# A change to a kernel

A Trainium2 kernel in raw Bass. Each change is traced through the code before it is run; then its result is given, and at the end why.

## The inputs

From the reference program:

~~~python
kernel_name = 'mk_adaln_d1_jaxref_r8_9aa6c8'
~~~

The reference program's inputs, by name, type and shape:

~~~text
L0_attn_u: float32 [4, 512, 256]
L0_attn_W_in: float32 [4640, 256]
L0_attn_conv_w: float32 [4352, 1, 4]
L0_attn_conv_b: float32 [4352]
L0_attn_z_bias: float32 [256]
L0_attn_D: float32 [32]
L0_attn_W_out: float32 [256, 256]
L0_ffn_W1: float32 [1024, 256]
L0_ffn_W2: float32 [256, 1024]
L0_ffn_W3: float32 [1024, 256]
L0_c: float32 [4, 256]
L0_wmod: float32 [256, 1536]
~~~

## The kernel

This version passes the check below. Parts that the changes do not touch are left out, as marked.

~~~python
from contextlib import ExitStack
import concourse.bass as bass
from concourse import mybir
F32 = mybir.dt.float32
F32R = mybir.dt.float32r
BF16 = mybir.dt.bfloat16
ALU = mybir.AluOpType
ACT = mybir.ActivationFunctionType
P = 128
B, L, D = 4, 512, 256
NH, HD, NS = 32, 8, 64
HID = 1024
TAPS = 4
KT = D // P
CH = L // P
TT = B * CH
JH = 4
NG = NH // JH
GT = 4
# ... lines 20 to 24 left out
EPS = 1e-5
# ... lines 26 to 29 left out
V0 = [0, 3, 5]
NV = 6
ORDER = (1, 0, 3, 2)
PLACE = [ORDER.index(t) for t in range(GT)]
def adaln_ssm_ffn_kernel(nc, u, w_bc, w_x, w_a, w_z, conv, d_rows, z_bias, w_out, w13, w2, c_t, wmod,
                         consts, out, sums_d, gates_d):
    with ExitStack() as ctx:
        def sb(name, shape, dt, where=ctx):
            return where.enter_context(nc.sbuf_tensor(name, shape, dt))
        def sem(name):
            return ctx.enter_context(nc.semaphore(name))
        ps = ctx.enter_context(nc.psum_tensor("ps", [P, 8, BANK], F32))
# ... lines 42 to 45 left out
        ident, triu, strict, ones, hadamard = (cst[:, i, :] for i in range(5))
# ... lines 47 to 50 left out
        d_ch = sb("d_ch", [P, KT], F32)
# ... lines 52 to 61 stand in the diff
        xn2 = sb("xn2", [P, CH, D], F32)
        reg_a = ExitStack()
        wmod_sb = sb("wmod_sb", [P, KT, 6 * D], F32, reg_a)
        u_sb = sb("u_sb", [P, TT, D], F32, reg_a)
        xn = sb("xn", [P, 2, CH, D], F32, reg_a)
        wx_raw = sb("wx_raw", [P, 2, KT, P], F32, reg_a)
        wx_hi = sb("wx_hi", [P, 2, KT, P], F32R, reg_a)
        wx_lo = sb("wx_lo", [P, 2, KT, P], F32R, reg_a)
        h32 = sb("h32", [P, 2, KT, L], F32, reg_a)
        reg_a.close()
        e_rows = u_sb[:, TT - 2:TT, :].rearrange("p t d -> p (t d)")
# ... lines 73 to 77 left out
        sums = sb("sums", [P, JH, L], F32, reg_b)
# ... lines 79 to 83 left out
        c_silu = sb("c_silu", [P, KT, B], F32, reg_b)
        p_tok = sb("p_tok", [P, TT, NH], F32, reg_b)
        dec = sb("dec", [P, NV, B, NH], F32, reg_b)
        conv_sb = sb("conv_sb", [P, NG * GT + 2, TAPS + 1], F32, reg_b)
        cw_act = sb("cw_act", [P, GT, 2], F32, reg_b)
        cw_dve = sb("cw_dve", [P, GT, 3], F32, reg_b)
        p_slot = sb("p_slot", [P, TT, JH], F32, reg_b)
# ... lines 91 to 102 stand in the diff
        xds = sb("xds", [P, 2, NV, GC], F32, reg_b)
# ... lines 104 to 109 left out
        xt = sb("xt", [P, KT, L], F32)
# ... lines 111 to 113 left out
        hid_lo = sb("hid_lo", [P, NM, L], F32R)
# ... lines 115 to 120 stand in the diff
        y_d = nc.dram_tensor("y_parts", (B * NG * P, L), F32).ap()
        x_d = nc.dram_tensor("x_channels", (B * KT * P, L), F32).ap()
        e_d = nc.dram_tensor("decay_rows", (B * NH, L), F32).ap()
        names = """
# ... lines 125 to 132 stand in the diff
        eps2 rs2 xn2_done lnT2 h32b_done h2hi_done h2lo_done up_mm silu_done hid_done hhi2 hlo2 down_mm out_mul
        x2_done st_x0 st_x1 e_rows st_e st_y0 st_y1 ld_y0 ld_y1 ld_rows y_scaled ysum y_x
# ... lines 135 to 138 left out
        def _(sp):
            def load(dst, src, name):
                sp.dma_start(dst, src).then_inc(s[name], 16)
            u_b = u.rearrange("(b c p) d -> b p c d", b=B, p=P)
            out_b = out.rearrange("(b c p) d -> b p c d", b=B, p=P)
            load(c_sb[:], c_t, "ld_c")
# ... lines 145 to 154 stand in the diff
            load(wmod_sb[:, :, 2 * D:], wmod[:, :, 2 * D:], "ld_wmod2")
            for kt in range(KT):
                heads = d_rows[0:1, kt * 16:(kt + 1) * 16].rearrange("o (h x) -> (o h) x", x=1).unsqueeze(1)
                load(d_ch[:, kt:kt + 1], heads.to_broadcast([16, HD, 1]), "ld_d")
            load(wz_raw[:], w_z, "ld_wz")
# ... lines 160 to 175 stand in the diff
                    sp.wait_ge(s["exp_done"], 4 * q + j - 3)
                row = sums_d[bass.ds(b * NH + g * JH + j, 1), :]
                sp.dma_start(sums[:, j, :], row.to_broadcast([P, L])).then_inc(s[f"ld_sum{j}"], 16)
            def store_y(g, b):
                sp.wait_ge(s["yt_ev"], g * B + b + 1)
                sp.dma_start(y_d[bass.ds((b * NG + g) * P, P), :], yt_sb[:, b % 2, :]).then_inc(s[f"st_y{b % 2}"], 16)
            def step(g, b, gr):
                for j in range(3):
                    load_sum(g, b, j)
                if gr is not None:
                    store_y(gr, (b - 2) % B)
                load_sum(g, b, 3)
# ... lines 188 to 196 left out
            def load_group(g):
                sp.wait_ge(s["w_split"], g * (2 * GT))
# ... lines 199 to 217 stand in the diff
                    if b == 1:
# ... lines 219 to 222 left out
            load(stage[:, 0:NM * D], w2, "ld_w2")
# ... lines 224 to 230 stand in the diff
            load_rows(0)
            sp.wait_ge(s["bfly"], 6)
            sp.wait_ge(s["st_y0"], 16 * ((NG - 1) * B // 2 - 1))
# ... lines 234 to 236 left out
            sp.wait_ge(s["st_y0"], 16 * ((NG - 1) * B // 2 + 1))
            load_y(0, 1)
            step(NG - 1, B - 1, NG - 1)
            sp.wait_ge(s["proj2"], NG * B)
# ... lines 241 to 267 left out
        def _(pe):
            mm = nc.tensor.matmul
            def split_mm(o, w_hi, w_lo, x_hi, x_lo, first, last):
                mm(o, w_hi, x_hi, start=first, stop=False)
                mm(o, w_hi, x_lo, start=False, stop=False)
                return mm(o, w_lo, x_hi, start=False, stop=last)
            def modulation(kinds, bank):
                pe.wait_ge(s["c_silu_done"], 1)
                for k, kind in enumerate(kinds):
                    for m in range(KT):
                        o = ps[:, bank, (2 * k + m) * B:(2 * k + m + 1) * B]
                        for kt in range(KT):
                            i = mm(o, wmod_sb[:, kt, kind * D + m * P:kind * D + (m + 1) * P], c_silu[:, kt, :],
                                   start=(kt == 0), stop=(kt == KT - 1))
                i.then_inc(s["mod_mm"], 1)
            def norm_transposes(b):
                pe.wait_ge(s["xn_done"], CH * (b + 1))
                if b:
                    pe.wait_ge(s["h32_done"], KT * b)
                for c in range(CH):
                    for kt in range(KT):
                        i = nc.tensor.transpose(ps[:, 2 + kt, c * P:(c + 1) * P],
# ... lines 290 to 333 stand in the diff
                for kt in range(KT):
                    i = split_mm(ps[:, PROJ_BANK[t], :], wg_hi[:, t, kt, :], wg_lo[:, t, kt, :],
# ... lines 336 to 373 stand in the diff
                    pe.wait_ge(s["bt_ev"], 2 * q + p)
                if not first and p == 0:
# ... lines 376 to 380 left out
            def scores(q, b, p, first):
                pe.wait_ge(s[f"taps{p}"], 3 * q + 3)
                pe.wait_ge(s[f"taps{2 + p}"], 3 * q + 3)
# ... lines 384 to 390 stand in the diff
                        for a in range(2):
# ... lines 392 to 398 left out
            def states(q, b):
# ... lines 400 to 402 left out
                for p in range(2):
                    for c in range(CH - 1):
                        n = CH - 1 - c
                        for a in range(2):
# ... lines 407 to 409 left out
                            i = mm(o, b_tok[:, p, c * P + NS * a:c * P + NS * (a + 1)],
                                   xds[:, b % 2, V0[c]:V0[c] + n, HD * j:HD * (j + 1)],
                                   start=(c == 0), stop=(c == CH - 2), skip_group_check=True)
                            if p and c == CH - 2:
# ... lines 414 to 420 stand in the diff
                        p, a = divmod(j, 2)
                        mm(ps[QD * j:QD * j + YW, 7, c * P:(c + 1) * P], st_sb[:, p, a, c - 1, :],
# ... lines 423 to 450 left out
            def step(g, b, gq, gr):
                bq, br = (b - 1) % B, (b - 2) % B
                q = gq * B + bq
                r = gr * B + br if gr is not None else None
                first = r is None
                proj(g, b, 1)
                if r is not None:
                    states(r, br)
                    scores(r, br, 1, False)
                b_transposes(q, bq, 0, first)
                proj(g, b, 0)
                proj(g, b, 3)
                proj(g, b, 2)
                if r is not None:
                    inter(r, br, isinstance(r, int) and r == 0)
# ... lines 466 to 484 stand in the diff
                step(0, b, gq=0, gr=(None if b == 1 else 0))
            with pe.Fori(1, NG) as g:
# ... lines 487 to 564 left out
        def _(act):
            af = nc.scalar.activation
            act.wait_ge(s["ld_c"], 16)
            af(c_exp[:], c_sb[:], ACT.Exp, scale=-1.0).then_inc(s["c_exp_done"], 1)
            def h_parts(b):
                act.wait_ge(s["lnT_mm"], b + 1)
                for kt in range(KT):
# ... lines 572 to 612 stand in the diff
                    if t == 1:
                        act.wait_ge(s["score"], 8 * (n - 1))
                    elif t:
                        act.wait_ge(s["intra"], JH * (n - 1))
                act.wait_ge(s[f"proj{t}"], n + 1)
# ... lines 618 to 636 stand in the diff
            def decays(q, b, j, first):
                act.wait_ge(s["masked"], 4 * q + j + 1)
                if not first:
                    act.wait_ge(s["mixed"], 2 * q + j // 2 - 1)
                for c in range(CH):
                    i = af(decay[:, j, c * P:(c + 1) * P], sums[:, j, c * P:(c + 1) * P], ACT.Exp, scale=-1.0,
                           bias=p_slot[:, b * CH + c, j:j + 1])
                i.then_inc(s["exp_done"], 1)
            def state_copies(r):
                act.wait_ge(s["state"], 2 * r + 2)
                for a in range(2):
                    own = slice(NS * a, NS * (a + 1))
                    src = ps[own, 6, 3 * P:3 * P + 48].rearrange("n (p t w) -> n p t w", p=2, t=3)
                    nc.scalar.copy(st_sb[own, :, a, :, HD:2 * HD], src).then_inc(s["st_copy"], 1)
            def y_evacuate(r, half, before):
# ... lines 652 to 654 left out
                nc.scalar.copy(yt_sb[:, half, :], ps[:, 7, :]).then_inc(s["yt_ev"], 1)
            def w2_upper(n):
# ... lines 657 to 662 stand in the diff
                r = gr * B + (b - 2) % B if gr is not None else None
                if b == 0:
                    act.wait_ge(s["tap_a2"], g * B)
                    nc.scalar.copy(cw_act[:], conv_sb[:, bass.ds(g * GT, GT), TAPS - 1:TAPS + 1]).then_inc(s["cwa"], 1)
                if b == 1:
                    if not (isinstance(g, int) and g == 0):
                        act.wait_ge(s["exp_done"], g * 4 * B)
                    nc.scalar.copy(p_slot[:], p_tok[:, :, bass.ds(g * JH, JH)]).then_inc(s["p_sl"], 1)
# ... lines 671 to 707 stand in the diff
                for b in range(B):
                    step(g, b, gq=(g - 1 if b == 0 else g), gr=(g - 1 if b < 2 else g))
            last, r = NG * B - 1, NG * B - 2
            def silu_gate(b):
                for zt in range(2):
# ... lines 713 to 715 left out
                    af(sz[:, zt, :], ps[:, (4 if b else 0) + zt, :], ACT.Silu, bias=zb_sb[:, zt:zt + 1]).then_inc(s["silu_z"], 1)
# ... lines 717 to 762 left out
        def _(dve):
# ... lines 764 to 769 stand in the diff
            nc.vector.reciprocal(c_exp[:], c_exp[:]).then_inc(s["c_rec"], 1)
            dve.wait_ge(s["c_rec"], 1)
            tt(c_silu[:], c_sb[:], c_exp[:], ALU.mult).then_inc(s["c_silu_done"], 1)
            dve.wait_ge(s["c_silu_done"], 1)
# ... lines 774 to 791 stand in the diff
            def statistics1(b):
                dve.wait_ge(s[f"ld_u{b}"], 16)
                statistics(u_sb[:, b * CH:(b + 1) * CH, :], b, norm1_names)
            def normalise1(b):
# ... lines 796 to 815 stand in the diff
                nc.vector.tensor_copy(shift[:, n], mod[:, 0]).then_inc(s["mod_ev"], 1)
                ts(scale1[:, n], mod[:, 1], 1.0, None, ALU.add).then_inc(s["mod_ev"], 1)
# ... lines 818 to 851 stand in the diff
                if not first:
                    dve.wait_ge(s["intra"], JH * q)
                tt(mix[:, 2 * p:2 * p + 2, :], ps[:, 2:4, :], decay[:, 2 * p:2 * p + 2, :],
                   ALU.mult).then_inc(s["mixed"], 1)
            def tap(g, b, t, k):
                n = g * B + b
                if k == 0:
                    dve.wait_ge(s[f"tap_a{t}"], n + 1)
                else:
                    dve.wait_ge(s[f"taps{t}"], 3 * n + k)
                d = k + 1
# ... lines 863 to 871 stand in the diff
                h = w2_hi[:, 2 * n:2 * n + 2, :].rearrange("p m d -> p (m d)")
                tt(w, ps[:, 4 + n % 2, :], h.bitcast(F32), ALU.subtract).then_inc(s["w2_split"], 1)
            def y_scale(b, kt):
                dve.wait_ge(s["ld_rows"], 32 * KT * (b + 1))
                dve.wait_ge(s[f"ld_y{kt}"], 32 * (b + 1))
                tt(yo[:, kt, :], yo[:, kt, :], ee[:, kt, :], ALU.mult).then_inc(s["y_scaled"], 1)
# ... lines 878 to 887 left out
            def step(g, b, gq, first=False, front=False):
                q = gq * B + (b - 1) % B
                if b == 0:
                    dve.wait_ge(s["taps2"], g * (3 * B))
                    nc.vector.tensor_copy(cw_dve[:], conv_sb[:, bass.ds(g * GT, GT), 0:3]).then_inc(s["cwd"], 1)
# ... lines 893 to 897 left out
                tap(g, b, 1, 1)
# ... lines 899 to 904 stand in the diff
                tap(g, b, 3, 0)
# ... lines 906 to 911 left out
                tap(g, b, 3, 2)
# ... lines 913 to 923 stand in the diff
# ... lines 924 to 1016 left out
        def _(pool):
            gp = nc.gpsimd
            def await_unit(name, value):
# ... lines 1020 to 1028 stand in the diff
            def split_tile(g, t):
                n = (g * GT + PLACE[t]) * 2
                gp.tensor_copy(wg_hi[:, t], wg_raw[:, t]).then_inc(s["w_split"], 1)
                await_unit("w_split", n + 1)
# ... lines 1033 to 1057 stand in the diff
                    k = CH - 1 - c
# ... lines 1059 to 1062 left out
                    gp.tensor_tensor(o4, x4, d4, ALU.mult).then_inc(s["xds_done"], 1)
            def own_x(g, n, b, early):
# ... lines 1065 to 1067 left out
                gp.tensor_copy(xs[:, b % 2, :, :, 0:HD], x.rearrange("p c (j e) -> p c j e", j=JH)).then_inc(s["xs_done"], 1)
# ... lines 1069 to 1084 left out
            def step(g, b, split=False, ffn_tile=None, front=False):
                n = g * B + b
                early = isinstance(n, int) and n < 2
                if split:
                    await_unit("ld_wg", (g + 2) * 16)
                    split_after(g, b, 1)
                if front:
                    y_scale(0, 0)
                mask(n, 0)
                if split:
                    split_after(g, b, 0)
                mask(n, 1)
                scale_by_decays(g, n, b, early)
                if front:
                    y_add(0, 0)
                if split:
                    split_after(g, b, 3)
                    split_after(g, b, 2)
                mask(n, 2)
                own_x(g, n, b, early)
                if front:
                    y_scale(0, 1)
                    y_add(0, 1)
# ... lines 1108 to 1116 stand in the diff
                    pool.wait_ge(s["ld_w13"], 16)
                    pool.wait_ge(s["xp_mm"], 2 * B)
# ... lines 1119 to 1125 stand in the diff
                gp.tensor_tensor(lo, raw, hi.bitcast(F32), ALU.subtract).then_inc(s["w13_split"], 1)
# ... lines 1127 to 1130 left out
            def butterfly(k):
                w = 1 << k
                src = half[k % 2].rearrange("p (n e w d) -> p n e (w d)", e=2, w=w, d=D)
                dst = half[1 - k % 2].rearrange("p (n e w d) -> p n e (w d)", e=2, w=w, d=D)
# ... lines 1135 to 1166 left out
    taps = np.concatenate([conv_w, f["L0_attn_conv_b"][:, None]], axis=1)
# ... lines 1168 to 1207 left out
    args.append(nc.dram_tensor("gate_rows", (B, 2 * D), _mybir.dt.float32).ap())
# ... lines 1209 to 1211 left out
~~~

## The check

Each version is built for the chip and then run in the instruction-level simulator with its race detector on. The run must end, and the outputs must be finite and agree with the reference within bounds. A version can fail by a data race, a semaphore race, a deadlock, NaN or inf, wrong values, a read of memory that it has not written, or a refusal by the build. The simulator fills memory that was never written with NaN and refuses most reads of bytes that still belong to an earlier tile. The race detector takes semaphore waits and drains, with what follows from them, as order. Queue order serves between TensorE's matmuls and transposes, except in the row-tile case below; on another engine it does not order a compute instruction's write after an earlier compute instruction's read, whatever the distance. It also counts as data races, when nothing orders them, two engines on one PSUM bank and 32-partition quadrant, reads included; two matmuls from different row tiles of one tiling mode into one bank and quadrant; and two Pool instructions in which different Q7 cores both read or both write the same 16 partitions, the cores being counted from each operand's start partition. A wait on an engine's compute instruction covers its earlier compute instructions. Most reads of SBUF or PSUM bytes last written under another tensor's name are refused, padding included.

## Change 1, to the kernel above

~~~diff
--- before.py
+++ after.py
@@ -52,10 +52,11 @@
         gates = sb("gates", [P, B, 2, D], F32)
         shift = sb("shift", [P, 2, KT, B], F32)
         scale1 = sb("scale1", [P, 2, KT, B], F32)
-        stats = sb("stats", [P, CH, 6], F32)
-        meanvar = sb("meanvar", [P, CH, 2], F32)
-        vareps = sb("vareps", [P, CH], F32)
-        rstd = sb("rstd", [P, CH], F32)
+        stats = sb("stats", [P, 2, CH, 6], F32)
+        meanvar = sb("meanvar", [P, 2, CH, 2], F32)
+        vareps = sb("vareps", [P, 2, CH], F32)
+        rstd = sb("rstd", [P, 2, CH], F32)
+        totals = sb("totals", [P, NV], F32)
         minus_half = sb("minus_half", [P, CH], F32)
         stage = sb("stage", [P, 2 * NM * D], F32)
         ee = sb("ee", [P, KT, L], F32)
@@ -91,12 +92,14 @@
         acc = sb("acc", [P, 2, GT, L], F32, reg_b)
         decay = sb("decay", [P, JH, L], F32, reg_b)
         reg_c = ExitStack()
-        a_abs = sb("a_abs", [P, TT * NH], F32, reg_c)
-        a_exp = sb("a_exp", [P, TT * NH], F32, reg_c)
+        a_work = sb("a_work", [P, 2 * L], F32, reg_c)
+        a_abs, a_exp = (a_work[:, i * L:(i + 1) * L] for i in range(2))
+        dec_t = a_work[:, 0:NV * P].rearrange("p (v l) -> p v l", v=NV)
         sums_t = sb("sums_t", [P, L], F32, reg_c)
         wa_sb = sb("wa_sb", [P, KT, NH], F32, reg_c)
-        sp_a = sb("sp_a", [P, B, CH, NH], F32, reg_c)
+        sp_a = sb("sp_a", [P, L], F32, reg_c)
         wz_raw = sb("wz_raw", [P, 2, KT, P], F32, reg_c)
+        reset = sb("reset", [P, L], F32, reg_c)
         reg_c.close()
         mix = sb("mix", [P, JH, L], F32, reg_b)
         b_tok = sb("b_tok", [P, 2, 3 * P], F32, reg_b)
@@ -115,6 +118,7 @@
         h32b = sb("h32b", [P, KT, L], F32)
         h2_hi = sb("h2_hi", [P, KT, L], F32R)
         h2_lo = sb("h2_lo", [P, KT, L], F32R)
+        zeros = sums[:, 2, 0:L // 2].bitcast(BF16)
         yi = stage[:, 0:KT * L].rearrange("p (k l) -> p k l", k=KT)
         yo = stage[:, KT * L:2 * KT * L].rearrange("p (k l) -> p k l", k=KT)
         gb_out = stage[:, 2 * KT * L:2 * KT * L + 2 * D].rearrange("p (n c d) -> p n c d", n=2, c=1)
@@ -125,8 +129,8 @@
         ld_c ld_wmod ld_wmod2 ld_u0 ld_u1 ld_u2 ld_u3 ld_cst ld_wx ld_wa ld_conv ld_sum0 ld_sum1 ld_sum2 ld_sum3
         st_sums ld_d ld_wg ld_wz ld_zb ld_wo ld_w13 ld_w2 ld_res st_out c_exp_done c_one c_rec c_silu_done
         mod_mm mod_ev gate_mm gate_abs gate_sign gate_ev st_gates ld_gates bnst bnag eps1 rs half_set xn_done
-        lnT_mm h32_done hhi_done hlo_done wx_split wz_split xp_mm xtap xtaps xT_mm xtok_ev a_mm abs_done
-        aexp_done aln_done sp_done ptok_mm dk_mm dec_done p_copy sumsT_mm sumsT_ev st_zero w_split cwa
+        lnT_mm h32_done hhi_done hlo_done wx_split wz_split xp_mm xtap xtaps0 xtaps1 xT_mm xtok_ev a_mm abs_done
+        aexp_done aln_done sp_done totals ptok_mm dk_mm decT_done dec_done zero_set reset_set p_copy sums_done st_zero w_split cwa
         cwd p_sl pool_waits dve_waits pe_waits proj0 proj1 proj2 proj3 tap_a0 tap_a1 tap_a2 tap_a3 taps0 taps1
         taps2 taps3 bt bt_ev exp_done score mixed state st_copy masked xds_done xs_done intra yt_ev xs_zero
         w13_hi_done w13_split bfly w2_mm w2_hi_done w2_split z_mm silu_z gated oproj res_mul x1_done bn2 ag2
@@ -145,10 +149,10 @@
             load(u_sb[:, 0:CH, :], u_b[0], "ld_u0")
             load(cst[:], consts, "ld_cst")
             load(wmod_sb[:, :, 0:2 * D], wmod[:, :, 0:2 * D], "ld_wmod")
+            load(u_sb[:, CH:2 * CH, :], u_b[1], "ld_u1")
             load(wx_raw[:], w_x, "ld_wx")
-            load(u_sb[:, CH:2 * CH, :], u_b[1], "ld_u1")
+            load(u_sb[:, 2 * CH:3 * CH, :], u_b[2], "ld_u2")
             load(wa_sb[:], w_a, "ld_wa")
-            load(u_sb[:, 2 * CH:3 * CH, :], u_b[2], "ld_u2")
             load(conv_sb[:], conv, "ld_conv")
             load(u_sb[:, 3 * CH:, :], u_b[3], "ld_u3")
             load(wg_raw[:], w_bc[0], "ld_wg")
@@ -160,16 +164,17 @@
             load(zb_sb[:], z_bias, "ld_zb")
             load(wo_sb[:], w_out, "ld_wo")
             load(stage[:], w13, "ld_w13")
-            for b in range(B):
+            def store_x(b):
                 for t in range(KT):
                     n = KT * b + t
-                    sp.wait_ge(s["xtaps"], 3 * (n + 1))
+                    sp.wait_ge(s[f"xtaps{t}"], 3 * (b + 1))
                     sp.dma_start(x_d[n * P:(n + 1) * P, :], acc[:, n // GT, n % GT, :]).then_inc(s[f"st_x{n // GT}"], 16)
-            sp.wait_ge(s["sumsT_ev"], 1)
-            for c in range(CH):
-                sp.dma_start(sums_d.rearrange("(b h) (c l) -> c h b l", b=B, c=CH)[c],
-                             sums_t[c * NH:(c + 1) * NH, :].rearrange("h (b l) -> h b l", b=B)).then_inc(s["st_sums"], 16)
-            sp.wait_ge(s["st_sums"], 16 * CH)
+            store_x(0)
+            store_x(1)
+            sp.wait_ge(s["sums_done"], 1)
+            sp.dma_start(sums_d, sums_t[:]).then_inc(s["st_sums"], 16)
+            sp.wait_ge(s["st_sums"], 16)
+            sp.wait_ge(s["hlo_done"], KT * B)
             def load_sum(g, b, j, first=False):
                 q = g * B + b
                 if not first:
@@ -199,19 +204,20 @@
                 sp.dma_start(wg_raw[:], w_bc[bass.ds(g, 1)].rearrange("a p t k m -> p (a t) k m")).then_inc(s["ld_wg"], 16)
             for j in range(JH):
                 load_sum(0, 0, j, first=True)
+            store_x(2)
+            store_x(3)
             load_group(1)
+            step(0, 1, None)
             sp.wait_ge(s["e_rows"], 1)
-            for c in range(CH):
-                sp.dma_start(e_d.rearrange("(b h) (c l) -> c h b l", b=B, c=CH)[c],
-                             e_rows[c * NH:(c + 1) * NH, :].rearrange("h (b l) -> h b l", b=B)).then_inc(s["st_e"], 16)
+            sp.dma_start(e_d, e_rows).then_inc(s["st_e"], 16)
             sp.wait_ge(s["gate_ev"], 1)
             sp.dma_start(gates_d, xn[0:B, 0, 0:2, :].rearrange("b k d -> b (k d)")).then_inc(s["st_gates"], 16)
             sp.wait_ge(s["st_gates"], 16)
             for b in range(B):
                 sp.dma_start(gates[:, b].rearrange("p k d -> p (k d)"),
                              gates_d[b:b + 1, :].to_broadcast([P, 2 * D])).then_inc(s["ld_gates"], 16)
-            for b in range(1, B):
-                step(0, b, 0 if b > 1 else None)
+            for b in range(2, B):
+                step(0, b, 0)
             def group(g):
                 for b in range(B):
                     step(g, b, (g - 1 if b < 2 else g))
@@ -224,7 +230,7 @@
             group(GW)
             with sp.Fori(GW + 1, NG - 1) as g:
                 group(g)
-            sp.wait_ge(s["st_e"], 16 * CH)
+            sp.wait_ge(s["st_e"], 16)
             sp.wait_ge(s["st_x0"], 16 * GT)
             sp.wait_ge(s["st_x1"], 16 * GT)
             sp.wait_ge(s["w_split"], NG * 2 * GT)
@@ -290,44 +296,63 @@
                                                 xn[:, b % 2, c, kt * P:(kt + 1) * P], ident)
                 i.then_inc(s["lnT_mm"], 1)
             def gate_rows():
-                pe.wait_ge(s["h32_done"], KT * B)
+                pe.wait_ge(s["dec_done"], 2)
+                pe.wait_ge(s["ld_wmod2"], 16)
                 for k, kind in enumerate((2, 5)):
                     for kt in range(KT):
-                        i = mm(ps[0:B, 2, k * D:(k + 1) * D], c_silu[:, kt, :],
+                        i = mm(ps[0:B, 7, k * D:(k + 1) * D], c_silu[:, kt, :],
                                wmod_sb[:, kt, kind * D:(kind + 1) * D], start=(kt == 0), stop=(kt == KT - 1))
                 i.then_inc(s["gate_mm"], 1)
             def x_project(b):
                 pe.wait_ge(s["hlo_done"], KT * (b + 1))
                 for xt in range(2):
-                    n = 2 * b + xt
-                    if n >= 2:
-                        pe.wait_ge(s["xtaps"], 3 * (n - 1))
+                    if b >= 2:
+                        pe.wait_ge(s[f"xtaps{xt}"], 3 * (b - 1))
                     for kt in range(KT):
-                        i = split_mm(ps[:, xt, :], wx_hi[:, xt, kt, :], wx_lo[:, xt, kt, :],
+                        i = split_mm(ps[:, GT * (b % 2) + xt, :], wx_hi[:, xt, kt, :], wx_lo[:, xt, kt, :],
                                      ht_hi[:, kt, b * L:(b + 1) * L], ht_lo[:, kt, b * L:(b + 1) * L],
                                      kt == 0, kt == KT - 1)
                     i.then_inc(s["xp_mm"], 1)
-            def a_project(b):
-                pe.wait_ge(s["h32_done"], KT * (b + 1))
-                for c in range(CH):
-                    t = b * CH + c
-                    for kt in range(KT):
-                        i = mm(ps[:, 6, t * NH:(t + 1) * NH], h32[:, b % 2, kt, c * P:(c + 1) * P], wa_sb[:, kt, :],
-                               start=(kt == 0), stop=(kt == KT - 1))
-                i.then_inc(s["a_mm"], 1)
+            def a_project(b0):
+                pe.wait_ge(s["h32_done"], KT * (b0 + 2))
+                for kt in range(KT):
+                    for b in (b0, b0 + 1):
+                        i = mm(ps[b * NH:(b + 1) * NH, 6, :], wa_sb[:, kt, :], h32[:, b % 2, kt, :],
+                               start=(kt == 0), stop=(kt == KT - 1), skip_group_check=True)
+                        if kt == KT - 1:
+                            i.then_inc(s["a_mm"], 1)
             def x_transposes(b):
                 for xt in range(2):
                     n = 2 * b + xt
-                    pe.wait_ge(s["xtaps"], 3 * (n + 1))
+                    pe.wait_ge(s[f"xtaps{xt}"], 3 * (b + 1))
                     if n >= 2:
                         pe.wait_ge(s["xtok_ev"], n - 1)
+                    else:
+                        pe.wait_ge(s["h32_done"], KT * B)
                     for c in range(CH):
-                        i = nc.tensor.transpose(ps[:, 4 + xt, c * P:(c + 1) * P],
+                        i = nc.tensor.transpose(ps[:, 2 + xt, c * P:(c + 1) * P],
                                                 acc[:, n // GT, n % GT, c * P:(c + 1) * P], ident)
                     i.then_inc(s["xT_mm"], 1)
+            def p_transposes():
+                pe.wait_ge(s["sums_done"], 1)
+                for c in range(CH):
+                    i = nc.tensor.transpose(ps[:, 7, c * P:(c + 1) * P], sums_t[:, c * P:(c + 1) * P], ident)
+                i.then_inc(s["ptok_mm"], 1)
+            def decay_transposes():
+                pe.wait_ge(s["sp_done"], 1)
+                pe.wait_ge(s["p_copy"], 1)
+                pe.wait_ge(s["decT_done"], NV)
+                for v in range(NV):
+                    i = nc.tensor.transpose(ps[:, 6 + v // 4, (v % 4) * P:(v % 4 + 1) * P], dec_t[:, v, :], ident)
+                i.then_inc(s["dk_mm"], 1)
+            def warm(n):
+                for k in range(n):
+                    mm(ps[:, 5, :], zeros[:, 0:P], zeros[:], start=True, stop=True)
             def proj(g, b, t):
                 n = g * B + b
-                if not (isinstance(n, int) and n == 0):
+                if isinstance(n, int) and n == 0:
+                    pe.wait_ge(s[f"xtaps{t % 2}"], 3 * (3 + t // 2))
+                else:
                     pe.wait_ge(s[f"taps{t}"], 3 * n)
                 if b == 0:
                     pe.wait_ge(s["w_split"], (g * GT + PLACE[t]) * 2 + 2)
@@ -336,38 +361,39 @@
                                  ht_hi[:, kt, b * L:(b + 1) * L], ht_lo[:, kt, b * L:(b + 1) * L],
                                  kt == 0, kt == KT - 1)
                 i.then_inc(s[f"proj{t}"], 1)
+            pe.wait_ge(s["zero_set"], 1)
+            warm(20)
+            pe.wait_ge(s["ld_wmod"], 16)
+            modulation((0, 1), 0)
             pe.wait_ge(s["ld_cst"], 16)
             norm_transposes(0)
-            pe.wait_ge(s["ld_wmod"], 16)
-            modulation((0, 1), 0)
+            warm(8)
+            norm_transposes(1)
+            norm_transposes(2)
+            pe.wait_ge(s["ld_wa"], 16)
+            a_project(0)
             pe.wait_ge(s["mod_ev"], 2)
             pe.wait_ge(s["wx_split"], 2)
-            pe.wait_ge(s["ld_wa"], 16)
-            for b in range(B):
-                if b + 1 < B:
-                    norm_transposes(b + 1)
-                a_project(b)
-                x_project(b)
-                if b:
-                    x_transposes(b - 1)
-            x_transposes(B - 1)
-            pe.wait_ge(s["xtaps"], 3 * 2 * B)
-            proj(0, 0, 1)
+            x_project(0)
+            norm_transposes(3)
+            x_project(1)
+            a_project(2)
+            x_project(2)
+            x_transposes(0)
+            x_project(3)
             pe.wait_ge(s["ld_wmod2"], 16)
             modulation((3, 4), 7)
-            pe.wait_ge(s["sp_done"], 1)
+            x_transposes(1)
             pe.wait_ge(s["mod_ev"], 4)
-            mm(ps[:, 7, :], triu, sp_a[:].rearrange("p b c h -> p (b c h)"), start=True,
-               stop=True).then_inc(s["ptok_mm"], 1)
-            pe.wait_ge(s["xtok_ev"], 2 * B)
-            for c in range(CH - 1):
-                for t in range(CH - 1 - c):
-                    v = V0[c] + t
-                    o = ps[:, 4 + v // 3, (v % 3) * B * NH:(v % 3 + 1) * B * NH]
-                    i = mm(o, strict, sp_a[:, :, c, :], start=True, stop=(t == 0))
-                    for k in range(t):
-                        i = mm(o, ones, sp_a[:, :, c + 1 + k, :], start=False, stop=(k == t - 1))
-            i.then_inc(s["dk_mm"], 1)
+            p_transposes()
+            proj(0, 0, 1)
+            proj(0, 0, 0)
+            x_transposes(2)
+            decay_transposes()
+            proj(0, 0, 3)
+            proj(0, 0, 2)
+            x_transposes(3)
+            gate_rows()
             def b_transposes(q, b, p, first):
                 pe.wait_ge(s[f"taps{p}"], 3 * q + 3)
                 if not first or p:
@@ -384,7 +410,7 @@
                 if not first or p:
                     pe.wait_ge(s["mixed"], 2 * q + p)
                 else:
-                    pe.wait_ge(s["gate_ev"], 1)
+                    pe.wait_ge(s["xtok_ev"], 2 * B)
                 pe.sem_inc(s["pe_waits"], 1)
                 for c in range(CH):
                     for h in range(2):
@@ -414,7 +440,9 @@
                                 i.then_inc(s["state"], 1)
             def inter(q, b, first):
                 pe.wait_ge(s["st_copy"], 2 * q + 2)
-                if not first:
+                if first:
+                    pe.wait_ge(s["gate_ev"], 1)
+                else:
                     pe.wait_ge(s["yt_ev"], q)
                 for c in range(1, CH):
                     for j in range(JH):
@@ -466,19 +494,6 @@
                     intra(r, br)
                 scores(q, bq, 0, first)
                 b_transposes(q, bq, 1, first)
-            pe.wait_ge(s["p_copy"], 1)
-            for b in range(B):
-                i = nc.tensor.transpose(ps[:, 6, b * P:(b + 1) * P],
-                                        p_tok[:, b * CH:(b + 1) * CH, :].rearrange("p c h -> p (c h)"), ident)
-            i.then_inc(s["sumsT_mm"], 1)
-            proj(0, 0, 0)
-            gate_rows()
-            pe.wait_ge(s["dec_done"], 1)
-            proj(0, 0, 3)
-            proj(0, 0, 2)
-            pe.wait_ge(s["sumsT_ev"], 1)
-            pe.wait_ge(s["dec_done"], 1)
-            pe.wait_ge(s["p_copy"], 1)
             pe.wait_ge(s["st_zero"], 1)
             pe.wait_ge(s["xs_zero"], 1)
             for b in range(1, B):
@@ -572,41 +587,44 @@
                     n = KT * b + kt
                     if b >= 2:
                         act.wait_ge(s["hlo_done"], n - 3)
-                        act.wait_ge(s["a_mm"], b - 1)
+                        act.wait_ge(s["a_mm"], 2)
                     af(h32[:, b % 2, kt, :], ps[:, 2 + kt, :], ACT.Identity, bias=shift[:, 0, kt, b:b + 1],
                        scale=scale1[:, 0, kt, b:b + 1]).then_inc(s["h32_done"], 1)
                 for kt in range(KT):
                     act.wait_ge(s["h32_done"], KT * b + kt + 1)
                     nc.scalar.copy(ht_hi[:, kt, b * L:(b + 1) * L], h32[:, b % 2, kt, :]).then_inc(s["hhi_done"], 1)
-            def x_tap(b):
-                for xt in range(2):
-                    n = 2 * b + xt
-                    act.wait_ge(s["xp_mm"], n + 1)
-                    w = conv_sb[:, NG * GT + xt, :]
-                    af(acc[:, n // GT, n % GT, :], ps[:, xt, :], ACT.Identity, bias=w[:, TAPS:TAPS + 1],
-                       scale=w[:, TAPS - 1:TAPS]).then_inc(s["xtap"], 1)
+            def x_tap(b, xt):
+                n = 2 * b + xt
+                act.wait_ge(s["xp_mm"], n + 1)
+                w = conv_sb[:, NG * GT + xt, :]
+                af(acc[:, n // GT, n % GT, :], ps[:, GT * (b % 2) + xt, :], ACT.Identity, bias=w[:, TAPS:TAPS + 1],
+                   scale=w[:, TAPS - 1:TAPS]).then_inc(s["xtap"], 1)
             def x_evacuate(b):
                 for xt in range(2):
                     n = 2 * b + xt
                     act.wait_ge(s["xT_mm"], n + 1)
                     nc.scalar.copy(x_tok[:, b * CH:(b + 1) * CH, xt * P:(xt + 1) * P],
-                                   ps[:, 4 + xt, :].rearrange("p (c m) -> p c m", c=CH)).then_inc(s["xtok_ev"], 1)
+                                   ps[:, 2 + xt, :].rearrange("p (c m) -> p c m", c=CH)).then_inc(s["xtok_ev"], 1)
             act.wait_ge(s["mod_ev"], 2)
+            h_parts(0)
+            h_parts(1)
             act.wait_ge(s["ld_conv"], 16)
-            h_parts(0)
-            for b in range(B):
-                if b + 1 < B:
-                    h_parts(b + 1)
-                x_tap(b)
-                if b:
-                    x_evacuate(b - 1)
+            h_parts(2)
+            x_tap(0, 0)
+            x_tap(0, 1)
+            h_parts(3)
+            x_tap(1, 0)
+            x_tap(1, 1)
             act.wait_ge(s["a_mm"], B)
-            af(a_abs[:], ps[:, 6, :], ACT.Abs).then_inc(s["abs_done"], 1)
+            af(a_abs, ps[:, 6, :], ACT.Abs).then_inc(s["abs_done"], 1)
             act.wait_ge(s["abs_done"], 1)
-            af(a_exp[:], a_abs[:], ACT.Exp, scale=-1.0).then_inc(s["aexp_done"], 1)
+            af(a_exp, a_abs, ACT.Exp, scale=-1.0).then_inc(s["aexp_done"], 1)
+            x_tap(2, 0)
             act.wait_ge(s["aexp_done"], 1)
-            af(a_exp[:], a_exp[:], ACT.Ln, bias=1.0).then_inc(s["aln_done"], 1)
-            x_evacuate(B - 1)
+            af(a_exp, a_exp, ACT.Ln, bias=1.0).then_inc(s["aln_done"], 1)
+            x_tap(2, 1)
+            x_evacuate(0)
+            x_tap(3, 0)
             def last_tap(g, b, t):
                 n = g * B + b
                 if not (isinstance(n, int) and n < 2):
@@ -618,19 +636,28 @@
                 af(acc[:, b % 2, t, :], ps[:, PROJ_BANK[t], :], ACT.Identity, bias=cw_act[:, t, 1:2],
                    scale=cw_act[:, t, 0:1]).then_inc(s[f"tap_a{t}"], 1)
             nc.scalar.copy(cw_act[:], conv_sb[:, 0:GT, TAPS - 1:TAPS + 1]).then_inc(s["cwa"], 1)
-            act.wait_ge(s["xT_mm"], 2 * B)
+            act.wait_ge(s["sums_done"], 1)
+            for c in range(CH - 1):
+                for v in range(V0[c], V0[c] + CH - 1 - c):
+                    act.wait_ge(s["totals"], c + 1)
+                    af(dec_t[:, v, :], sums_t[:, c * P:(c + 1) * P], ACT.Exp,
+                       bias=totals[:, v:v + 1]).then_inc(s["decT_done"], 1)
+            x_tap(3, 1)
+            x_evacuate(1)
             act.wait_ge(s["cwa"], 1)
             act.wait_ge(s["st_x0"], 16 * GT)
+            act.wait_ge(s["xT_mm"], GT)
             last_tap(0, 0, 1)
+            last_tap(0, 0, 0)
+            x_evacuate(2)
             act.wait_ge(s["dk_mm"], 1)
-            for k in range(2):
-                i = af(dec[:, 3 * k:3 * k + 3, :, :].rearrange("p v b h -> p (v b h)"), ps[:, 4 + k, 0:3 * B * NH],
-                       ACT.Exp, scale=-1.0)
-            i.then_inc(s["dec_done"], 1)
-            act.wait_ge(s["sumsT_mm"], 1)
-            nc.scalar.copy(sums_t[:], ps[:, 6, :]).then_inc(s["sumsT_ev"], 1)
+            nc.scalar.copy(dec[:, 0:4].rearrange("p v b h -> p (v b h)"), ps[:, 6, :]).then_inc(s["dec_done"], 1)
+            nc.scalar.copy(dec[:, 4:6].rearrange("p v b h -> p (v b h)"), ps[:, 7, 0:2 * P]).then_inc(s["dec_done"], 1)
+            last_tap(0, 0, 3)
+            last_tap(0, 0, 2)
+            x_evacuate(3)
             act.wait_ge(s["xn_done"], CH * B)
-            af(e_rows, ps[:, 6, :], ACT.Exp, scale=-1.0).then_inc(s["e_rows"], 1)
+            af(e_rows, sums_t[:], ACT.Exp, scale=-1.0).then_inc(s["e_rows"], 1)
             def b_evacuate(q, p):
                 act.wait_ge(s["bt"], 2 * q + p + 1)
                 nc.scalar.copy(b_tok[:, p, :], ps[:, 6, 0:3 * P]).then_inc(s["bt_ev"], 1)
@@ -657,6 +684,10 @@
                 act.wait_ge(s["w2_mm"], n + 1)
                 nc.scalar.copy(w2_hi[:, 2 * n:2 * n + 2, :].rearrange("p m d -> p (m d)"),
                                ps[:, 4 + n % 2, :]).then_inc(s["w2_hi_done"], 1)
+            def gate_size():
+                act.wait_ge(s["gate_mm"], 1)
+                act.wait_ge(s["lnT_mm"], B)
+                af(xn[0:B, 0, 0:2, :].rearrange("b k d -> b (k d)"), ps[0:B, 7, :], ACT.Abs).then_inc(s["gate_abs"], 1)
             def step(g, b, gq, gr, first=False):
                 bq = (b - 1) % B
                 q = gq * B + bq
@@ -671,37 +702,27 @@
                     act.wait_ge(s["p_sl"], g + 1)
                 if r is not None:
                     state_copies(r)
-                if not first:
-                    decays(q, bq, 0, first)
-                    decays(q, bq, 1, first)
+                decays(q, bq, 0, first)
+                decays(q, bq, 1, first)
                 if b == 0:
                     act.wait_ge(s["cwa"], g + 1)
                 last_tap(g, b, 1)
+                last_tap(g, b, 0)
+                decays(q, bq, 2, first)
                 if first:
-                    b_evacuate(q, 0)
-                last_tap(g, b, 0)
-                if first:
-                    decays(q, bq, 0, first)
-                    decays(q, bq, 1, first)
-                decays(q, bq, 2, first)
-                if not first:
-                    b_evacuate(q, 0)
+                    gate_size()
+                b_evacuate(q, 0)
                 last_tap(g, b, 3)
                 last_tap(g, b, 2)
                 if r is not None:
                     y_evacuate(r, b % 2, gr * 2 + (b - 2) % B // 2)
                 b_evacuate(q, 1)
                 decays(q, bq, 3, first)
-            last_tap(0, 0, 0)
-            act.wait_ge(s["gate_mm"], 1)
-            act.wait_ge(s["lnT_mm"], B)
-            af(xn[0:B, 0, 0:2, :].rearrange("b k d -> b (k d)"), ps[0:B, 2, :], ACT.Abs).then_inc(s["gate_abs"], 1)
-            last_tap(0, 0, 3)
-            last_tap(0, 0, 2)
             act.wait_ge(s["st_x1"], 16 * GT)
             act.wait_ge(s["wz_split"], 2)
-            act.wait_ge(s["st_sums"], 16 * CH)
+            act.wait_ge(s["st_sums"], 16)
             act.wait_ge(s["st_zero"], 1)
+            act.wait_ge(s["p_copy"], 1)
             for b in range(1, B):
                 step(0, b, gq=0, gr=(None if b == 1 else 0), first=(b == 1))
             with act.Fori(1, NG) as g:
@@ -764,6 +785,7 @@
             ts = nc.vector.tensor_scalar
             tt = nc.vector.tensor_tensor
             stt = nc.vector.scalar_tensor_tensor
+            nc.vector.memset(sums[:, 2, 0:L // 2], 0.0).then_inc(s["zero_set"], 1)
             dve.wait_ge(s["c_exp_done"], 1)
             ts(c_exp[:], c_exp[:], 1.0, None, ALU.add).then_inc(s["c_one"], 1)
             dve.wait_ge(s["c_one"], 1)
@@ -774,18 +796,18 @@
             def statistics(src, n, names):
                 st, ag, ep, rs, done = names
                 for c in range(CH):
-                    nc.vector.bn_stats(stats[:, c, :], src[:, c, :]).then_inc(s[st], 1)
+                    nc.vector.bn_stats(stats[:, n % 2, c, :], src[:, c, :]).then_inc(s[st], 1)
                 for c in range(CH):
                     dve.wait_ge(s[st], n * CH + c + 1)
                     dve.sem_inc(s["dve_waits"], 1)
-                    nc.vector.bn_aggr(meanvar[:, c, :], stats[:, c, :]).then_inc(s[ag], 1)
+                    nc.vector.bn_aggr(meanvar[:, n % 2, c, :], stats[:, n % 2, c, :]).then_inc(s[ag], 1)
                 dve.wait_ge(s[ag], n * CH + CH)
-                ts(vareps[:], meanvar[:, :, 1], EPS, None, ALU.add).then_inc(s[ep], 1)
+                ts(vareps[:, n % 2], meanvar[:, n % 2, :, 1], EPS, None, ALU.add).then_inc(s[ep], 1)
             def normalise(src, dst, n, names):
                 st, ag, ep, rs, done = names
                 dve.wait_ge(s[rs], n + 1)
                 for c in range(CH):
-                    ts(dst[:, c, :], src[:, c, :], meanvar[:, c, 0:1], rstd[:, c:c + 1], ALU.subtract,
+                    ts(dst[:, c, :], src[:, c, :], meanvar[:, n % 2, c, 0:1], rstd[:, n % 2, c:c + 1], ALU.subtract,
                        ALU.mult).then_inc(s[done], 1)
             norm1_names = ("bnst", "bnag", "eps1", "rs", "xn_done")
             norm2_names = ("bn2", "ag2", "eps2", "rs2", "xn2_done")
@@ -796,20 +818,15 @@
                 if b >= 2:
                     dve.wait_ge(s["lnT_mm"], b - 1)
                 normalise(u_sb[:, b * CH:(b + 1) * CH, :], xn[:, b % 2], b, norm1_names)
-            def taps(a, bank, w, name, n, between=()):
-                for k in range(TAPS - 1):
-                    d = k + 1
-                    if k:
-                        dve.wait_ge(s[name], n + k)
-                    stt(a[:, d:], ps[:, bank, 0:L - d], w[:, TAPS - 1 - d:TAPS - d], a[:, d:], ALU.mult,
-                        ALU.add).then_inc(s[name], 1)
-                    if k < len(between):
-                        between[k]()
-            def x_taps(b):
-                for xt in range(2):
-                    n = 2 * b + xt
+            def x_tap(b, xt, k):
+                n = 2 * b + xt
+                if k:
+                    dve.wait_ge(s[f"xtaps{xt}"], 3 * b + k)
+                else:
                     dve.wait_ge(s["xtap"], n + 1)
-                    taps(acc[:, n // GT, n % GT, :], xt, conv_sb[:, NG * GT + xt, :], "xtaps", 3 * n)
+                a, w, d = acc[:, n // GT, n % GT, :], conv_sb[:, NG * GT + xt, :], k + 1
+                stt(a[:, d:], ps[:, GT * (b % 2) + xt, 0:L - d], w[:, TAPS - 1 - d:TAPS - d], a[:, d:], ALU.mult,
+                    ALU.add).then_inc(s[f"xtaps{xt}"], 1)
             def modulation(n):
                 dve.wait_ge(s["mod_mm"], n + 1)
                 mod = ps[:, 7 * n, 0:2 * KT * B].rearrange("p (k m b) -> p k m b", k=2, m=KT)
@@ -818,34 +835,52 @@
             def gate_rows():
                 size, sign = (xn[0:B, i, 0:2, :].rearrange("b k d -> b (k d)") for i in range(2))
                 dve.wait_ge(s["gate_abs"], 1)
-                ts(sign, ps[0:B, 2, :], 0.0, 2.0, ALU.is_ge, ALU.mult).then_inc(s["gate_sign"], 1)
+                ts(sign, ps[0:B, 7, :], 0.0, 2.0, ALU.is_ge, ALU.mult).then_inc(s["gate_sign"], 1)
                 ts(size, size, 0.25, None, ALU.max).then_inc(s["gate_sign"], 1)
                 dve.wait_ge(s["gate_sign"], 2)
                 stt(size, sign, -1.0, size, ALU.add, ALU.mult).then_inc(s["gate_ev"], 1)
             statistics1(0)
             normalise1(0)
-            dve.wait_ge(s["ld_wx"], 16)
-            nc.vector.tensor_copy(wx_hi[:], wx_raw[:]).then_inc(s["wx_split"], 1)
-            dve.wait_ge(s["wx_split"], 1)
-            tt(wx_lo[:], wx_raw[:], wx_hi[:].bitcast(F32), ALU.subtract).then_inc(s["wx_split"], 1)
             statistics1(1)
             modulation(0)
+            statistics1(2)
             normalise1(1)
-            statistics1(2)
             normalise1(2)
             statistics1(3)
+            normalise1(3)
             dve.wait_ge(s["ld_conv"], 16)
-            x_taps(0)
-            normalise1(3)
-            for b in range(1, B):
-                x_taps(b)
+            for b in range(2):
+                for k in range(TAPS - 1):
+                    x_tap(b, 0, k)
+                    x_tap(b, 1, k)
+            x_tap(2, 0, 0)
             dve.wait_ge(s["aln_done"], 1)
-            stt(sp_a[:].rearrange("p b c h -> p (b c h)"), ps[:, 6, :], 0.0, a_exp[:], ALU.max,
-                ALU.add).then_inc(s["sp_done"], 1)
+            stt(sp_a[:], ps[:, 6, :], 0.0, a_exp, ALU.max, ALU.add).then_inc(s["sp_done"], 1)
+            x_tap(2, 1, 0)
+            dve.wait_ge(s["sp_done"], 1)
+            dve.wait_ge(s["reset_set"], 2)
+            nc.vector.tensor_tensor_scan(sums_t[:], reset[:], sp_a[:], 0.0, ALU.mult, ALU.add).then_inc(s["sums_done"], 1)
+            x_tap(2, 0, 1)
+            dve.wait_ge(s["sums_done"], 1)
+            ends = sums_t[:].rearrange("p (c l) -> p c l", c=CH)[:, :, P - 1]
+            for c in range(CH - 1):
+                k = CH - 1 - c
+                nc.vector.tensor_tensor_scan(totals[:, V0[c]:V0[c] + k], reset[:, 1:1 + k], ends[:, c:CH - 1], 0.0,
+                                             ALU.mult, ALU.subtract).then_inc(s["totals"], 1)
+            x_tap(2, 1, 1)
+            x_tap(2, 0, 2)
+            x_tap(2, 1, 2)
             modulation(1)
+            x_tap(3, 0, 0)
+            x_tap(3, 1, 0)
+            dve.wait_ge(s["ptok_mm"], 1)
+            nc.vector.tensor_copy(p_tok[:].rearrange("p (b c) h -> p c b h", c=CH),
+                                  ps[:, 7, :].rearrange("p (c b h) -> p c b h", c=CH, b=B)).then_inc(s["p_copy"], 1)
+            x_tap(3, 0, 1)
+            x_tap(3, 1, 1)
+            x_tap(3, 0, 2)
+            x_tap(3, 1, 2)
             nc.vector.tensor_copy(cw_dve[:], conv_sb[:, 0:GT, 0:3]).then_inc(s["cwd"], 1)
-            dve.wait_ge(s["ptok_mm"], 1)
-            nc.vector.tensor_copy(p_tok[:].rearrange("p t h -> p (t h)"), ps[:, 7, :]).then_inc(s["p_copy"], 1)
             def mix_pair(q, p, first):
                 dve.wait_ge(s["score"], 8 * q + 4 * p + 4)
                 dve.wait_ge(s["exp_done"], 4 * q + 2 * p + 2)
@@ -863,9 +898,6 @@
                 a = acc[:, b % 2, t, :]
                 stt(a[:, d:], ps[:, PROJ_BANK[t], 0:L - d], cw_dve[:, t, TAPS - 1 - d:TAPS - d], a[:, d:], ALU.mult,
                     ALU.add).then_inc(s[f"taps{t}"], 1)
-            def conv_tile(g, b, t):
-                for k in range(TAPS - 1):
-                    tap(g, b, t, k)
             def w2_lower(n):
                 dve.wait_ge(s["w2_hi_done"], n + 1)
                 w = w2_lo[:, 2 * n:2 * n + 2, :].rearrange("p m d -> p (m d)")
@@ -899,6 +931,8 @@
                 tap(g, b, 0, 1)
                 tap(g, b, 1, 2)
                 tap(g, b, 0, 2)
+                if first:
+                    gate_rows()
                 mix_pair(q, 0, first)
                 if front:
                     y_own(0, 1)
@@ -913,11 +947,10 @@
                 mix_pair(q, 1, first)
                 tap(g, b, 2, 2)
             dve.wait_ge(s["cwd"], 1)
-            conv_tile(0, 0, 1)
-            conv_tile(0, 0, 0)
-            gate_rows()
-            conv_tile(0, 0, 3)
-            conv_tile(0, 0, 2)
+            for t in (0, 2):
+                for k in range(TAPS - 1):
+                    tap(0, 0, t + 1, k)
+                    tap(0, 0, t, k)
             for b in range(1, B):
                 step(0, b, gq=0, first=(b == 1))
             with dve.Fori(1, NG - 1) as g:
@@ -1020,9 +1053,12 @@
                 pool.wait_ge(s[name], value)
                 pool.sem_inc(s["pool_waits"], 1)
             gp.memset(minus_half[:], -0.5).then_inc(s["half_set"], 1)
-            gp.memset(rstd[:], 1.0).then_inc(s["half_set"], 1)
+            gp.memset(rstd[:, 0], 1.0).then_inc(s["half_set"], 1)
             pool.wait_ge(s["half_set"], 2)
-            gp.tensor_tensor(rstd[:], rstd[:], minus_half[:], ALU.pow).then_inc(s["half_set"], 1)
+            gp.tensor_tensor(rstd[:, 0], rstd[:, 0], minus_half[:], ALU.pow).then_inc(s["half_set"], 1)
+            gp.memset(reset[:], 1.0).then_inc(s["reset_set"], 1)
+            pool.wait_ge(s["reset_set"], 1)
+            gp.memset(reset[:].rearrange("p (c l) -> p c l", c=CH)[:, :, 0:1], 0.0).then_inc(s["reset_set"], 1)
             gp.memset(st_sb[:], 0.0).then_inc(s["st_zero"], 1)
             gp.memset(xs[:], 0.0).then_inc(s["xs_zero"], 1)
             pool.wait_ge(s["half_set"], 3)
@@ -1033,25 +1069,37 @@
                 gp.tensor_tensor(wg_lo[:, t], wg_raw[:, t], wg_hi[:, t].bitcast(F32), ALU.subtract).then_inc(s["w_split"], 1)
             def inverse_root(n, eps_name, name):
                 await_unit(eps_name, n + 1)
-                gp.tensor_tensor(rstd[:], vareps[:], minus_half[:], ALU.pow).then_inc(s[name], 1)
+                gp.tensor_tensor(rstd[:, n % 2], vareps[:, n % 2], minus_half[:], ALU.pow).then_inc(s[name], 1)
             def h_low(b):
                 for kt in range(KT):
                     pool.wait_ge(s["hhi_done"], KT * b + kt + 1)
                     gp.tensor_tensor(ht_lo[:, kt, b * L:(b + 1) * L], h32[:, b % 2, kt, :],
                                      ht_hi[:, kt, b * L:(b + 1) * L].bitcast(F32), ALU.subtract).then_inc(s["hlo_done"], 1)
             inverse_root(0, "eps1", "rs")
-            for b in range(B):
-                if b + 1 < B:
-                    inverse_root(b + 1, "eps1", "rs")
-                h_low(b)
+            pool.wait_ge(s["ld_wx"], 16)
+            gp.tensor_copy(wx_hi[:], wx_raw[:]).then_inc(s["wx_split"], 1)
+            pool.wait_ge(s["wx_split"], 1)
+            gp.tensor_tensor(wx_lo[:], wx_raw[:], wx_hi[:].bitcast(F32), ALU.subtract).then_inc(s["wx_split"], 1)
+            inverse_root(1, "eps1", "rs")
+            inverse_root(2, "eps1", "rs")
+            h_low(0)
+            inverse_root(3, "eps1", "rs")
+            h_low(1)
             pool.wait_ge(s["ld_wg"], 16)
-            for t in ORDER:
-                split_tile(0, t)
+            split_tile(0, 1)
+            split_tile(0, 0)
+            h_low(2)
+            h_low(3)
+            split_tile(0, 3)
+            split_tile(0, 2)
             pool.wait_ge(s["ld_wz"], 16)
             gp.tensor_copy(wz_hi[:], wz_raw[:]).then_inc(s["wz_split"], 1)
             pool.wait_ge(s["wz_split"], 1)
             gp.tensor_tensor(wz_lo[:], wz_raw[:], wz_hi[:].bitcast(F32), ALU.subtract).then_inc(s["wz_split"], 1)
             def scale_by_decays(g, n, b, early):
+                if isinstance(n, int) and n < B:
+                    pool.wait_ge(s["xtok_ev"], 2 * (n + 1))
+                    pool.wait_ge(s["dec_done"], 2)
                 if not early:
                     await_unit("state", 2 * (n - 1))
                 for c in range(CH - 1):
@@ -1108,9 +1156,7 @@
                 mask(n, 3)
                 if ffn_tile is not None:
                     split_ffn(ffn_tile)
-            pool.wait_ge(s["dec_done"], 1)
             pool.wait_ge(s["xs_zero"], 1)
-            pool.wait_ge(s["xtok_ev"], 2 * B)
             w13r = stage[:].rearrange("p (m h k n) -> p m h k n", m=NM, h=2, k=KT)
             def split_ffn(m):
                 if isinstance(m, int):
@@ -1119,7 +1165,7 @@
                     pool.wait_ge(s["hlo_done"], KT * B)
                     pool.wait_ge(s["a_mm"], B)
                     pool.wait_ge(s["st_gates"], 16)
-                    pool.wait_ge(s["st_e"], 16 * CH)
+                    pool.wait_ge(s["st_e"], 16)
                 hi, lo, raw = (w[:, bass.ds(m, 1)] for w in (w13_hi, w13_lo, w13r))
                 gp.tensor_copy(hi, raw).then_inc(s["w13_hi_done"], 1)
                 await_unit("w13_hi_done", m + 1)
~~~

### Trace

1. Hunks in order.
- 52: stats, meanvar, vareps and rstd gain a slot index; `totals` is new.
- 91: a_abs and a_exp become views of a_work, and dec_t is a third view over it. sp_a becomes [P, L], and `reset` is added to reg_c.
- 115: `zeros` is a bf16 view of sums[:, 2].
- 125: semaphore names.
- 145-224 (SP): load order, store_x split up, single DMAs for sums_d and e_d, and a new hlo_done wait.
- 290-373 (PE): gate rows move to bank 7, x projection alternates banks 0/1 and 4/5, a_project is transposed, x transposes use banks 2/3. p_transposes, decay_transposes and warm are new, and the order changes.
- 386, 414, 466: gate_ev moves into inter, and the old sums and gate block goes.
- 572-707 (ACT): new order, decay exponentials, gate_size.
- 764-947 (DVE): slots, x_tap, scans, p_copy.
- 1020-1125 (Pool): rstd slots, reset memsets, wx split, waits moved into scale_by_decays.

2. Layout and values. a_project writes `ps[b * NH:(b + 1) * NH, 6, :]`, so partition = (b h) and column = token. K is 128 rows, and each b has its own column quadrant. start clears a bank only in the written quadrants, so interleaving b0 and b0+1 over kt keeps both groups. The scan state is reset*state + sp_a with reset 0 at l = 0, 128, 256, 384: an inclusive per-chunk prefix, as triu gave. sums_d and e_d rows are b*NH+h by L, so the plain DMA matches.

3. Totals. For c=0, k=3: reset[:, 1:4] is 1 and state is state - end, giving -e0, -(e0+e1), -(e0+e1+e2). c=1 writes v=3,4 and c=2 writes v=5. dec_t[v] = exp(prefix + total). The old strict sum was end - prefix, plus later whole chunks, under exp(-x). The two are equal, and exponents stay at or below zero. Transposes give [l, (b h)]; four v fill bank 6 and two fill 0:256 of bank 7, matching the two copies into dec.

4. Could the scans read unset or stale data? DVE waits sp_done 1, `reset_set` 2 and then sums_done 1. ACT waits totals c+1 per chunk. dec_t overlaps a_abs and a_exp: the DVE read of a_exp precedes sums_done, and ACT's own read of a_abs is behind aexp_done. Ordered.

5. reg_c overlap in bytes from its start: a_work 0-4096, sums_t to 6144, wa to 6400, sp_a to 8448, wz_raw to 10496, reset to 12544. Later mix is 0-8192, b_tok to 11264, then xds, which newly overlaps reset. Pool writes xds only after `dec_done` 2, which follows dk_mm, decT_done 6 and totals 3: every scan has finished. b_tok on ACT follows wz_split, st_sums and totals 3. mix on DVE follows score (PE, past dec_t) and exp_done (ACT, past e_rows, with st_sums waited there). If GC is JH*HD = 32, xds ends at 12800, past reset; the line setting GC is left out.

6. Does `zeros` lie on live reg_a bytes? reg_a spans 51200 bytes, with h32 at 43008-51200. Lines 73-77, which place sums, are left out. The h32 write by h_parts(0) is released by lnT_mm 1, ahead of warm(8), so an overlap with h32[:, 0] would race. The waits of split_ffn indicate the FFN weights sit first; four such buffers total 49152 bytes, putting sums[:, 0] on the tail of h32 and sums[:, 2] past reg_a. The new `sp.wait_ge(s["hlo_done"], KT * B)` agrees with that. 256 fp32 give 512 bf16, one bank of output. Later load_sum into sums[:, 2] follows sums_done, hence a_mm, hence the warm matmuls.

7. Statistics slots. stat2's bn_aggr writes meanvar[:, 0] after normalise1(0) read it on the same DVE. mod_mm no longer covers xn_done, since PE modulation now comes before norm_transposes(0). Does anything order it? DVE waits bnst 5 and up, raised by its own bn_stats issued after normalise1(0), and a wait on a compute instruction covers the engine's earlier compute instructions.

8. PSUM banks 0/1/4/5. Modulation uses bank 0, and mod_ev 2 is waited before x_project(0). b=2 waits xtaps 3 (b=0 done), b=3 waits 6. proj(0,0,t) waits xtaps{t%2} at 9,9,12,12: right if PROJ_BANK is (0,1,4,5). That line is left out, but the old order (tiles 1,0 before dec_done, 3,2 after) puts 0,1 in the low pair.

9. Banks 2/3. x_transposes(0) waits h32_done 8, all reads done; later ones wait xtok_ev n-1. The first scores waits xtok_ev 8. Bank 6: abs waits a_mm 4; decay_transposes waits sp_done; b_transposes comes after PE's dec_done 2. Bank 7: mod_ev 4, then p_transposes, p_copy, decay transposes, dec_done 2, gate rows, ACT abs before the DVE sign, then gate_ev in inter. Each handoff has its wait.

10. h32 reuse. n=4 waits hlo_done 1 and n=7 waits 4; a_mm 2 follows both kt of b=0 and b=1. acc reuse: last_tap(0,0,·) waits st_x0 64 and xT_mm 4; step(0,1) follows st_x1 64 and xT_mm 8. p_slot copy follows p_copy. e_rows follows xn_done 16.

11. Deadlock walk. PE a_project(0) needs h32 4; ACT h_parts(2) needs a_mm 2 and hlo 1,2; Pool h_low(0) follows inverse_root(2), needing only DVE stat2. x_project(2) needs hlo 6 after two split tiles (ld_wg). DVE waits aln_done after x_tap(2,0,0), which needs xp_mm 5; that x_project(2) needs xtaps 3, already issued. DVE modulation(1) needs PE past x_project(3), xtaps 6, issued. x_evacuate(1) needs x_transposes(1), xtok_ev 2, issued before. proj(0,0,1) needs xtaps1 9, issued before DVE waits on ptok_mm. x_transposes(2) needs xtok_ev 4, raised before last_tap(0,0,1).

12. Step (0,1). ACT gate_size needs gate_mm, issued by PE before its step. DVE gate_rows precedes mix_pair(0,0), and ACT reaches gate_size with proj0 2 only, so no cycle. SP step(0,1,None) needs exp_done up to 4, and nothing on that path needs gates or e_d. Pool mask 2 follows xtok_ev 2 and dec_done 2. It runs through.

13. Pool's wx split uses tensor_copy and subtract on SBUF, legal there as for wz. PE waits wx_split 2.

14. Forecast: every traced handoff holds. The riskiest new access is reset under xds and b_tok, closed by dec_done 2 and the totals waits. Remaining doubt sits on the unseen placement of sums and PROJ_BANK; a race would be the failure there.

Verdict before the run: it passes the check (chance of passing: 82 in 100).

### Result

The version passed the check. It also gave the right result on a Trainium2 chip.

## Why change 1 passed

A near version failed with a data race:

~~~text
PsumBankConflict: PSUM bank conflict (core 0): Activation READ(ps) and the earlier PE WRITE(ps) both use PSUM bank 3, partitions 0-31, and nothing orders them: the earlier instruction is PE instruction #44 and engine Activation is only synchronized with PE instructions through #36.
Prior Instruction I-790 :  PE Matmult out=[dt.float32@ps_set+1536:[[4096, 128], [1, 512]]] in=[dt.bfloat16@sums_set:[[4096, 128], [1, 512]], dt.bfloat16@sums_set:[[4096, 128], [1, 128]]] start_tensor_calc=True stop_tensor_calc=True tile_size=(128, 128) tile_position=(0, 0) 
[cut]
~~~

From that version to this one:

~~~diff
--- before.py
+++ after.py
@@ -119,5 +119,5 @@
         h2_hi = sb("h2_hi", [P, KT, L], F32R)
         h2_lo = sb("h2_lo", [P, KT, L], F32R)
-        zeros = sums[:, 0, 0:L // 2].bitcast(BF16)
+        zeros = sums[:, 2, 0:L // 2].bitcast(BF16)
         yi = stage[:, 0:KT * L].rearrange("p (k l) -> p k l", k=KT)
         yo = stage[:, KT * L:2 * KT * L].rearrange("p (k l) -> p k l", k=KT)
@@ -175,4 +175,5 @@
             sp.dma_start(sums_d, sums_t[:]).then_inc(s["st_sums"], 16)
             sp.wait_ge(s["st_sums"], 16)
+            sp.wait_ge(s["hlo_done"], KT * B)
             def load_sum(g, b, j, first=False):
                 q = g * B + b
@@ -347,5 +348,5 @@
             def warm(n):
                 for k in range(n):
-                    mm(ps[:, 3, :], zeros[:, 0:P], zeros[:], start=True, stop=True)
+                    mm(ps[:, 5, :], zeros[:, 0:P], zeros[:], start=True, stop=True)
             def proj(g, b, t):
                 n = g * B + b
@@ -785,5 +786,5 @@
             tt = nc.vector.tensor_tensor
             stt = nc.vector.scalar_tensor_tensor
-            nc.vector.memset(sums[:, 0, 0:L // 2], 0.0).then_inc(s["zero_set"], 1)
+            nc.vector.memset(sums[:, 2, 0:L // 2], 0.0).then_inc(s["zero_set"], 1)
             dve.wait_ge(s["c_exp_done"], 1)
             ts(c_exp[:], c_exp[:], 1.0, None, ALU.add).then_inc(s["c_one"], 1)
~~~

The version holds because the filler matmuls write a bank that nobody is reading: `mm(ps[:, 5, :], zeros[:, 0:P], zeros[:], start=True, stop=True)`. `warm(8)` follows `norm_transposes(0)`, whose `lnT_mm` increment already lets `h_parts(0)` read `ps[:, 2 + kt, :]`, banks 2 and 3, on ACT. No wait stands between those reads and the fillers. Bank 5 is first read by ACT after `xp_mm` reaches 4, raised by PE's later `x_project(1)`, so the fillers are covered.

The near version had `ps[:, 3, :]`. Its message names bank 3, a Matmult with bfloat16 operands from `sums_set`, and PE #44 against synchronization through #36. The count fits: 20 fillers, 8 modulation matmuls and 8 transposes make 36, and eight more fillers make 44. The reader is likely the kt = 1 `h32` activation. The rule, one bank and quadrant for two engines at a time, comes from the check and the Trainium skill's PSUM page, which reports an error and wrong data on the chip.

The move of `zeros` to `sums[:, 2]` and `sp.wait_ge(s["hlo_done"], KT * B)` also differ. The wait likely keeps the first `sums` loads off `h32` bytes that Pool still reads; the placement is left out, and no message shows it (not run).

The trace in hindsight. The forecast was right, but no step decided the bank of the fillers. Step 6 saw that `lnT_mm` 1 releases `h_parts(0)` "ahead of warm(8)", yet applied it only to SBUF bytes; step 8 lists banks 0/1/4/5 without the `warm` writes. Step 14 named `reset` under `xds` as the riskiest access, not this one.

Step 12 is false in "ACT reaches gate_size with proj0 2 only": `decays(q, bq, 2, first)` stands before it and waits `masked` 3, and `last_tap(g, b, 1)` waits `proj1` 2. Pool raises `masked` 3 without DVE's step, so there is still no cycle.

Steps 5, 6 and 8 rested on left-out `GC`, `sums` placement and `PROJ_BANK`. The pass settles in the simulator that none of them breaks.

To carry over. When filler matmuls are added after a transpose whose semaphore is already raised, check that their PSUM bank is not one that semaphore has just opened to another engine's reads.
